# A change to a kernel

A Trainium2 kernel in Tile for eight cores. Each change is traced through the code before it is run; then its result is given, and at the end why.

## The inputs

From the reference program:

~~~python
kernel_name = 'mk_adaln_d1_jaxref_r2_3463e7'
~~~

The reference program's inputs, by name, type and shape, before any split over the cores:

~~~text
L0_attn_x: bfloat16 [4, 2048, 512]
L0_attn_Wq: bfloat16 [512, 512]
L0_attn_bq: bfloat16 [512]
L0_attn_Wk: bfloat16 [512, 512]
L0_attn_bk: bfloat16 [512]
L0_attn_Wv: bfloat16 [512, 512]
L0_attn_bv: bfloat16 [512]
L0_attn_Wo: bfloat16 [512, 512]
L0_attn_bo: bfloat16 [512]
L0_ffn_Wg: bfloat16 [512, 16]
L0_ffn_bg: bfloat16 [16]
L0_ffn_W1: bfloat16 [16, 512, 2048]
L0_ffn_b1: bfloat16 [16, 2048]
L0_ffn_W2: bfloat16 [16, 2048, 512]
L0_ffn_b2: bfloat16 [16, 512]
L0_c: bfloat16 [4, 512]
L0_wmod: bfloat16 [512, 3072]
~~~

## The kernel

This version passes the check below.

~~~python
import concourse.bass as bass
from concourse import mybir
from concourse.bass import IndirectOffsetOnAxis
BF = mybir.dt.bfloat16
F32 = mybir.dt.float32
I32 = mybir.dt.int32
U32 = mybir.dt.uint32
ALU = mybir.AluOpType
ACTF = mybir.ActivationFunctionType
AX = mybir.AxisListType
GROUPS = [list(range(8))]
ROW = 259
SCALE = 1.0 / 32 ** 0.5
EPS = 1e-5
ALL = ("core_a", "core_b", "hbm")
def input_shard_spec():
    return {
        "L0_wmod": (None, ALL),
        "L0_attn_Wk": (None, ALL),
        "L0_attn_Wo": (ALL, None),
        "L0_ffn_W1": (ALL, None, None),
        "L0_ffn_b1": (ALL, None),
        "L0_ffn_W2": (ALL, None, None),
        "L0_ffn_b2": (ALL, None),
    }
def kernel(tc, ins, outs):
    nc = tc.nc
    V, S, G, T, SY = nc.vector, nc.scalar, nc.gpsimd, nc.tensor, nc.sync
    x4 = ins["L0_attn_x"]
    xflat = x4.rearrange("b l d -> (b l) d")
    out = outs[0].rearrange("b l d -> (b l) d")
    pid = nc.partition_id()
    xg = nc.dram_tensor("xg", [8192, ROW], I32)
    def after(later, earlier, why):
        tc.add_manual_dep(
            later.ins, earlier.ins.name,
            mybir.DependencyInfo(mybir.DependencyClass.Sync, mybir.DependencyReason.DATA), reason=why)
    with (
        tc.sbuf_pool(name="const", bufs=1) as cp,
        tc.sbuf_pool(name="wts", bufs=1) as wp,
        tc.psum_pool(name="ps", bufs=1) as ps,
    ):
        att = tc.sbuf_pool(name="att", bufs=2)
        kp = att.__enter__()
        S.preload_act_table_set("natural_log_exp_and_others")
        def early(shape, dt, name):
            return kp.tile(shape, dt, name=name, bufs=1)
        def tp_ps(shape, dt=BF):
            return ps.tile(shape, dt, name="tp", tag="tp", bufs=2)
        def mm_ps(shape, dt=F32):
            return ps.tile(shape, dt, name="mm", tag="mm", bufs=3)
        def sm_ps(shape, dt=F32):
            return ps.tile(shape, dt, name="sm", tag="sm", bufs=2)
        def load(eng, shape, name, src, dt=BF, pool=None):
            t = early(shape, dt, name) if pool is None else pool.tile(shape, dt, name=name)
            eng.dma_start(out=t[:], in_=src)
            return t
        c_sb = load(SY, [4, 512], "c_sb", ins["L0_c"][:, :])
        wm = load(S, [128, 4, 384], "wm", ins["L0_wmod"].rearrange("(t p) f -> p t f", p=128))
        vr = early([40, 128], BF, "vr")
        SY.dma_start(out=vr[32:36, :], in_=ins["L0_attn_bq"].rearrange("(t p) -> t p", p=128))
        SY.dma_start(out=vr[36:40, :], in_=ins["L0_attn_bv"].rearrange("(t p) -> t p", p=128))
        SY.dma_start(out=vr[0:32, :], in_=ins["L0_ffn_b1"].rearrange("e (t p) -> (e t) p", p=128))
        Wko = load(S, [128, 4, 64], "Wko", ins["L0_attn_Wk"].rearrange("(t p) d -> p t d", p=128))
        Wq = load(S, [128, 4, 512], "Wq", ins["L0_attn_Wq"].rearrange("(t p) d -> p t d", p=128))
        Woo = load(SY, [64, 512], "Woo", ins["L0_attn_Wo"][:, :])
        xt = early([128, 8, 512], BF, "xt")
        xv = xflat.rearrange("(j k p) d -> p j k d", k=8, p=128)
        def load_x(lo, hi, dep=None):
            d = SY.dma_start(out=xt[:, lo:hi, :], in_=xv[:, lo:hi, bass.ds(pid, 1), :])
            if dep is not None:
                after(d, dep, "the second half comes behind the modulation")
        load_x(0, 2)
        S_sb = load(SY, [64, 512], "S_sb", x4.rearrange("b (n s) d -> (b n) s d", s=128)[:, 0, :])
        Wv = load(SY, [128, 4, 512], "Wv", ins["L0_attn_Wv"].rearrange("(t p) d -> p t d", p=128))
        load_x(2, 4)
        bo4 = early([4, 512], BF, "bo4")
        Wg = cp.tile([128, 4, 16], BF, name="Wg")
        bg4 = early([4, 16], BF, "bg4")
        b2r = cp.tile([1, 2, 512], BF, name="b2r")
        def late_loads(dep):
            load_x(4, 8, dep)
            SY.dma_start(out=bo4[:], in_=ins["L0_attn_bo"].rearrange("(o d) -> o d", o=1).to_broadcast([4, 512]))
            SY.dma_start(out=Wg[:], in_=ins["L0_ffn_Wg"].rearrange("(t p) e -> p t e", p=128))
            SY.dma_start(out=bg4[:], in_=ins["L0_ffn_bg"].rearrange("(o d) -> o d", o=1).to_broadcast([4, 16]))
            SY.dma_start(out=b2r[:], in_=ins["L0_ffn_b2"].rearrange("(o e) d -> o e d", o=1))
        W1s = [wp.tile([128, 4, 2048], BF, name="W1_%d" % e, bufs=1) for e in range(2)]
        W2s = [wp.tile([128, 16, 512], BF, name="W2_%d" % e, bufs=1) for e in range(2)]
        def load_w1(e, dep):
            for t in range(4):
                d = SY.dma_start(out=W1s[e][:, t, :], in_=ins["L0_ffn_W1"][e, t * 128:(t + 1) * 128, :])
                after(d, dep, "weights come behind the attention's loads")
        def load_w2(e, dep):
            for t in range(4):
                d = SY.dma_start(
                    out=W2s[e][:, t * 4:(t + 1) * 4, :],
                    in_=ins["L0_ffn_W2"][e, t * 512:(t + 1) * 512, :].rearrange("(t p) d -> p t d", p=128))
                after(d, dep, "weights come behind the attention's loads")
        def band(t, pat, lo, width, cm):
            G.affine_select(out=t, in_=t, pattern=pat, compare_op=ALU.is_ge, fill=0.0, base=lo, channel_multiplier=cm)
            G.affine_select(out=t, in_=t, pattern=[[-st, n] for st, n in pat], compare_op=ALU.is_ge, fill=0.0,
                            base=width - 1 - lo, channel_multiplier=-cm)
        ident = cp.tile([128, 128], BF, name="ident")
        identf = cp.tile([128, 128], F32, name="identf")
        with tc.high_priority():
            for one in (ident, identf):
                G.memset(one[:], 1.0)
                G.affine_select(out=one[:], in_=one[:], pattern=[[-1, 128]], compare_op=ALU.is_equal,
                                fill=0.0, base=0, channel_multiplier=1)
        warm = early([128, 512], BF, "warm")
        V.memset(warm[:], 0.0)
        wps = ps.tile([128, 512], F32, name="warmps", tag="ix", bufs=1)
        for i in range(6):
            T.matmul(wps[:], lhsT=warm[:, 0:128], rhs=warm[:], start=True, stop=True)
        triu = cp.tile([128, 128], BF, name="triu")
        G.memset(triu[:], 1.0)
        G.affine_select(out=triu[:], in_=triu[:], pattern=[[1, 128]], compare_op=ALU.is_gt,
                        fill=0.0, base=0, channel_multiplier=-1)
        ones = cp.tile([128, 128], BF, name="ones")
        G.memset(ones[:], 1.0)
        epsb = cp.tile([128, 1], F32, name="epsb")
        G.memset(epsb[:], EPS)
        zer = cp.tile([128, 64], F32, name="zer")
        G.memset(zer[:], 0.0)
        iota_i = cp.tile([128, 128], I32, name="iota_i")
        G.iota(iota_i[:], pattern=[[1, 128]], base=0, channel_multiplier=0)
        selT = cp.tile([4, 4, 128], BF, name="selT")
        G.tensor_copy(selT[:], ident[0:4, 0:4].unsqueeze(2).to_broadcast([4, 4, 128]))
        bsel = cp.tile([4, 64], BF, name="bsel")
        G.memset(bsel[:], 1.0)
        band(bsel[:], [[1, 64]], 0, 16, -16)
        moff = cp.tile([4, 64], BF, name="moff")
        G.tensor_scalar(moff[:], bsel[:], -1.0, 1e30, op0=ALU.add, op1=ALU.mult)
        pid2 = cp.tile([128, 2], I32, name="pid2")
        V.tensor_copy(pid2[:], iota_i[:, bass.ds(pid * 2, 2)])
        own = cp.tile([64, 8, 1], BF, name="own")
        V.tensor_copy(own[:], ident[0:64, 0:64].rearrange("p (j k) -> p j k", k=8)[:, :, bass.ds(pid, 1)])
        selh = cp.tile([64, 8, 128], BF, name="selh")
        prow_i = cp.tile([128, 1], I32, name="prow_i")
        G.iota(prow_i[:], pattern=[[0, 1]], base=1, channel_multiplier=1)
        prow = cp.tile([128, 1], F32, name="prow")
        G.tensor_copy(prow[:], prow_i[:])
        blkf = cp.tile([128, 64], BF, name="blkf")
        G.tensor_copy(blkf[:], iota_i[:, 0:64])
        shift = cp.tile([32, 4, 128], BF, name="shift")
        G.memset(shift[:], 1.0)
        G.affine_select(out=shift[:], in_=shift[:], pattern=[[-32, 4], [1, 128]], compare_op=ALU.is_equal,
                        fill=0.0, base=0, channel_multiplier=-1)
        ET = mybir.EngineType
        order = tc.manual_schedule(engines={ET.PE, ET.DVE, ET.Activation, ET.Pool})
        order.__enter__()
        def rstd_of(dst, var, n, P=128):
            lnv = kp.tile([P, n], F32, name="lnv%d" % n, bufs=4)
            S.activation(lnv[:], var, ACTF.Ln, bias=epsb[0:P, :])
            S.activation(dst, lnv[:], ACTF.Exp, scale=-0.5)
        Mb = early([128, 8, 5, 64], BF, "Mb")
        Nb = early([128, 8, 5, 64], BF, "Nb")
        Mloc = early([128, 5, 64], BF, "Mloc")
        Nloc = early([128, 5, 64], BF, "Nloc")
        G.memset(Mloc[:, 4, :], 0.0)
        G.memset(Nloc[:, 4, :], 0.0)
        mod = early([4, 8, 384], F32, "mod")
        mymod = early([4, 384], F32, "mymod")
        cc0 = tc.collective(replica_groups=GROUPS, shared_outs=[mod[:], Mb[:], Nb[:]], sems=3)
        cc = cc0.__enter__()
        modf = mod[:].rearrange("p a b -> p (a b)")
        def mrow(i):
            return modf[:, i * 512:(i + 1) * 512]
        cps0 = sm_ps([128, 4, 4], BF)
        for t in range(4):
            T.transpose(cps0[:, t, :], c_sb[:, t * 128:(t + 1) * 128], ident[0:4, 0:4])
        es = early([128, 4, 4], F32, "es")
        S.activation(es[:], cps0[:], ACTF.Exp, scale=-1.0)
        V.tensor_scalar(es[:], es[:], 1.0, None, op0=ALU.add)
        V.reciprocal(es[:], es[:])
        sT = early([128, 4, 4], F32, "sT")
        V.tensor_tensor(sT[:], es[:], cps0[:], op=ALU.mult)
        shi = early([128, 4, 4], BF, "shi")
        V.tensor_copy(shi[:], sT[:])
        slo = early([128, 4, 4], BF, "slo")
        V.tensor_tensor(slo[:], sT[:], shi[:], op=ALU.subtract)
        vps = tp_ps([128, 40])
        T.transpose(vps[:], vr[:], ident[0:40, 0:40])
        vcol = cp.tile([128, 40], F32, name="vcol")
        S.copy(vcol[:], vps[:])
        b4 = cp.tile([128, 8, 4], BF, name="b4")
        V.tensor_copy(b4[:], vcol[:, 32:40].unsqueeze(2).to_broadcast([128, 8, 4]))
        mps = mm_ps([4, 384])
        for i, st in enumerate((shi, slo)):
            for t in range(4):
                T.matmul(mps[:], lhsT=st[:, t, :], rhs=wm[:, t, :], start=(i == 0 and t == 0), stop=(i == 1 and t == 3))
        S.copy(mymod[:], mps[:])
        inc_mod = cc.remote_dma_broadcast_einops(mod[:], mymod[:], remote_sem=cc.sems[0], repeat="R p f -> S p R f")
        def product(dst, full, own, bias, loc, sem):
            p = mm_ps([128, 5, 64])
            for it in range(4):
                for et in range(4):
                    T.matmul(p[:, it, :], lhsT=full[:, et, it * 128:(it + 1) * 128], rhs=own[:, et, :], start=et == 0, stop=et == 3)
            for et in range(4):
                T.matmul(p[0:4, 4, :], lhsT=b4[:, bias + et, :], rhs=own[:, et, :], start=et == 0, stop=et == 3)
            S.copy(loc[:, 0:4, :], p[:, 0:4, :])
            last = S.copy(loc[0:4, 4, :], p[0:4, 4, :])
            return cc.remote_dma_broadcast_einops(
                dst[:].rearrange("p r a b -> p r (a b)"), loc[:].rearrange("p a b -> p (a b)"),
                remote_sem=sem, repeat="R p f -> S p R f"), last
        inc_m, _ = product(Mb, Wq, Wko, 0, Mloc, cc.sems[1])
        wop = tp_ps([128, 4, 64])
        for et in range(4):
            T.transpose(wop[:, et, :], Woo[:, et * 128:(et + 1) * 128], ident[0:64, 0:64])
        WoTo = early([128, 4, 64], BF, "WoTo")
        mvs = early([128, 8, 2], F32, "mvs")
        rs1 = early([128, 8], F32, "rs1")
        xhs = {}
        hT = early([128, 4, 8, 128], BF, "hT")
        def ln1_stats(j):
            st = kp.tile([128, 6], F32, name="st", bufs=4)
            V.bn_stats(st[:], xt[:, j, :])
            V.bn_aggr(mvs[:, j, :], st[:])
        def ln1_xh(j, eng):
            xhs[j] = kp.tile([128, 512], BF, name="xh", bufs=6)
            eng.tensor_scalar(xhs[j][:], xt[:, j, :], mvs[:, j, 0:1], rs1[:, j:j + 1], op0=ALU.subtract, op1=ALU.mult)
        def ln1_t(j):
            p = tp_ps([128, 4, 128])
            for t in range(4):
                T.transpose(p[:, t, :], xhs[j][:, t * 128:(t + 1) * 128], ident[:])
            return p
        def ln1_h(j, eng, p=None):
            b = j // 2
            p = ln1_t(j) if p is None else p
            for t in range(4):
                sc, bi = ca1[:, t, b:b + 1], cols[:, 0, t, b:b + 1]
                if eng is S or (eng is None and t < 2):
                    S.activation(hT[:, t, j, :], p[:, t, :], ACTF.Identity, bias=bi, scale=sc)
                else:
                    V.tensor_scalar(hT[:, t, j, :], p[:, t, :], sc, bi, op0=ALU.mult, op1=ALU.add)
        cols = cp.tile([128, 4, 4, 4], F32, name="cols")
        ca1 = cp.tile([128, 4, 4], F32, name="ca1")
        cb1 = cp.tile([128, 4, 4], F32, name="cb1")
        sbT = cp.tile([128, 4, 4], BF, name="sbT")
        gab = early([4, 512], BF, "gab")
        def mod_cols():
            ps_ = sm_ps([128, 4, 4, 4])
            for k, i in enumerate((0, 1, 3, 4)):
                for t in range(4):
                    T.transpose(ps_[:, k, t, :], modf[:, i * 512 + t * 128:i * 512 + (t + 1) * 128], identf[0:4, 0:4])
            V.tensor_copy(cols[:], ps_[:])
        def pair_rstd(j):
            rstd_of(rs1[:, j:j + 2], mvs[:, j:j + 2, 1], 2)
        ln1_stats(0)
        ln1_stats(1)
        V.tensor_copy(WoTo[:], wop[:])
        stS = kp.tile([64, 6], F32, name="stS")
        V.bn_stats(stS[:], S_sb[:])
        mvS = kp.tile([64, 2], F32, name="mvS")
        V.bn_aggr(mvS[:], stS[:])
        pair_rstd(0)
        rsS = kp.tile([64, 1], F32, name="rsS")
        rstd_of(rsS[:], mvS[:, 1:2], 1, 64)
        ln1_xh(0, V)
        ln1_xh(1, V)
        V.tensor_scalar(S_sb[:], S_sb[:], mvS[:, 0:1], rsS[:], op0=ALU.subtract, op1=ALU.mult)
        inc_n, _ = product(Nb, Wv, WoTo, 4, Nloc, cc.sems[2])
        t0, t1 = ln1_t(0), ln1_t(1)
        ln1_stats(2)
        G.tensor_copy(selh[:], own[:].to_broadcast([64, 8, 128]))
        cc.wait_inc(cc.sems[0], inc_mod, acquire=[mod[:]])
        mod_cols()
        V.tensor_scalar(ca1[:], cols[:, 1, :, :], 1.0, None, op0=ALU.add)
        pS = sm_ps([128, 4, 64], BF)
        for t in range(4):
            T.transpose(pS[:, t, :], S_sb[:, t * 128:(t + 1) * 128], ident[0:64, 0:64])
        ln1_h(0, V, t0)
        ln1_h(1, S, t1)
        hST = early([128, 4, 64], BF, "hST")
        hSf = early([128, 4, 4, 16], F32, "hSf")
        V.tensor_tensor(hSf[:], pS[:].rearrange("p t (b n) -> p t b n", b=4),
                        ca1[:].unsqueeze(3).to_broadcast([128, 4, 4, 16]), op=ALU.mult)
        V.tensor_tensor(hST[:].rearrange("p t (b n) -> p t b n", b=4), hSf[:],
                        cols[:, 0, :, :].unsqueeze(3).to_broadcast([128, 4, 4, 16]), op=ALU.add)
        tab = cp.tile([4, 3, 512], BF, name="tab")
        G.tensor_scalar(tab[:, 0, :], mrow(4), 1.0, None, op0=ALU.add)
        G.tensor_copy(tab[:, 1, :], mrow(3))
        up, dn, ge = (kp.tile([4, 512], F32, name=n, bufs=1) for n in ("gup", "gdn", "gge"))
        G.tensor_scalar(up[:], mrow(5), 0.25, None, op0=ALU.max)
        G.tensor_scalar(dn[:], mrow(5), -0.25, None, op0=ALU.min)
        G.tensor_scalar(ge[:], mrow(5), 0.0, None, op0=ALU.is_ge)
        G.tensor_tensor(up[:], up[:], dn[:], op=ALU.subtract)
        G.tensor_tensor(up[:], up[:], ge[:], op=ALU.mult)
        G.tensor_tensor(tab[:, 2, :], up[:], dn[:], op=ALU.add)
        for i in range(7):
            T.matmul(wps[:], lhsT=warm[:, 0:128], rhs=warm[:], start=True, stop=True)
        cc.wait_inc(cc.sems[1], inc_m, acquire=[Mb[:]])
        M = early([128, 4, 512], BF, "M")
        M4 = M[:].rearrange("p a (r b) -> p a r b", r=8)
        Mv = Mb[:].rearrange("p r a b -> p a r b")
        kbr = early([1, 512], BF, "kbr")
        V.tensor_copy(kbr[:].rearrange("p (r b) -> p r b", r=8), Mb[0:1, :, 4, :])
        S.copy(M4[:, :, 6:8, :], Mv[:, 0:4, 6:8, :])
        got_m = V.tensor_copy(M4[:, :, 0:6, :], Mv[:, 0:4, 0:6, :])
        late_loads(got_m)
        load_w1(0, got_m)
        sg = kp.tile([4, 512], F32, name="sg", bufs=1)
        mg = kp.tile([4, 512], F32, name="mg", bufs=1)
        S.activation(mg[:], mrow(2), ACTF.Abs, scale=2.0)
        kps = sm_ps([128, 4, 2], BF)
        for jt in range(4):
            T.transpose(kps[:, jt, 0:1], kbr[:, jt * 128:(jt + 1) * 128], ident[0:1, 0:1])
        kb = cp.tile([128, 4], F32, name="kb")
        V.tensor_scalar(kb[:], kps[:, :, 0], SCALE, None, op0=ALU.mult)
        qTs = {}
        def q_half(p, b, half, k):
            if half == 0 and k == 0:
                qTs[b] = kp.tile([128, 4, 256], BF, name="qT", bufs=3)
            jt = 2 * half + k
            for it in range(4):
                T.matmul(p[:, k, :], lhsT=M[:, it, jt * 128:(jt + 1) * 128],
                         rhs=hT[:, it, 2 * b:2 * b + 2, :].rearrange("p a s -> p (a s)"), start=it == 0, stop=it == 3)
        def q_out(p, b, half):
            for k in range(2):
                jt = 2 * half + k
                S.activation(qTs[b][:, jt, :], p[:, k, :], ACTF.Identity, bias=kb[:, jt:jt + 1], scale=SCALE)
        def make_q(b, half):
            p = mm_ps([128, 2, 256])
            q_half(p, b, half, 0)
            q_half(p, b, half, 1)
            q_out(p, b, half)
        def softmax_a(sc, P, n, tag):
            nb = kp.tile([P, 1], F32, name="nb" + tag)
            V.tensor_reduce(nb[:], sc, axis=AX.X, op=ALU.max, negate=True)
            sm = kp.tile([P, 1], F32, name="smm" + tag)
            ex = kp.tile([P, n], F32, name="ex" + tag)
            S.activation(ex[:], sc, ACTF.Exp, bias=nb[:], accum_out=sm[:])
            return ex, sm
        def softmax_b(dst, ex, sm):
            V.reciprocal(sm[:], sm[:])
            V.tensor_scalar(dst, ex[:], sm[:], None, op0=ALU.mult)
        qsp = sm_ps([128, 4, 64])
        for jt in range(4):
            for it in range(4):
                T.matmul(qsp[:, jt, :], lhsT=M[:, it, jt * 128:(jt + 1) * 128], rhs=hST[:, it, :], start=it == 0, stop=it == 3)
        ln1_stats(3)
        pair_rstd(2)
        qS = early([128, 4, 64], BF, "qS")
        V.scalar_tensor_tensor(qS[:], qsp[:], SCALE, kb[:].unsqueeze(2).to_broadcast([128, 4, 64]), op0=ALU.mult, op1=ALU.add)
        make_q(0, 0)
        gps = sm_ps([64, 64])
        for it in range(4):
            T.matmul(gps[:], lhsT=qS[:, it, :], rhs=hST[:, it, :], start=it == 0, stop=False)
        T.matmul(gps[:], lhsT=bsel[:], rhs=moff[:], start=False, stop=True)
        ln1_xh(2, V)
        ln1_xh(3, V)
        V.tensor_scalar(sg[:], mrow(2), 0.0, -0.5, op0=ALU.is_ge, op1=ALU.add)
        V.scalar_tensor_tensor(gab[:], mg[:], 0.5, sg[:], op0=ALU.max, op1=ALU.mult)
        ag = early([64, 64], BF, "ag")
        exg, smg = softmax_a(gps[:], 64, 64, "g")
        make_q(0, 1)
        softmax_b(ag[:], exg, smg)
        t2 = ln1_t(2)
        gbcs = []
        def gate_rows(b):
            p = mm_ps([128, 512])
            T.matmul(p[:], lhsT=selT[:, b, :], rhs=gab[:], start=True, stop=True)
            gbc = early([128, 512], BF, "gbc%d" % b)
            if b == 0:
                V.tensor_copy(gbc[:], p[:])
            else:
                S.copy(gbc[:], p[:])
            gbcs.append(gbc)
        t3 = ln1_t(3)
        g8 = mm_ps([64, 512])
        T.matmul(g8[:], lhsT=bsel[:], rhs=gab[:], start=True, stop=True)
        ga8 = early([64, 512], BF, "ga8")
        cc.wait_inc(cc.sems[2], inc_n, acquire=[Nb[:]])
        cc0.__exit__(None, None, None)
        live = [dict() for _ in range(8)]
        def scores(a):
            d = live[a]
            ba, s = divmod(a, 2)
            sc = sm_ps([128, 128])
            for it in range(4):
                T.matmul(sc[:], lhsT=qTs[ba][:, it, s * 128:(s + 1) * 128], rhs=hT[:, it, a, :], start=it == 0, stop=it == 3)
            d["ex"], d["sm"] = softmax_a(sc[:], 128, 128, "a")
        gate_rows(0)
        scores(0)
        rrow = early([4, 512], BF, "rrow")
        V.scalar_tensor_tensor(rrow[:].rearrange("p (r a) -> p r a", r=8), Nb[0:4, :, 4, :], 2.0,
                               bo4[:].rearrange("p (r a) -> p r a", r=8), op0=ALU.mult, op1=ALU.add)
        vsp = mm_ps([64, 512])
        for it in range(4):
            T.matmul(vsp[:], lhsT=hST[:, it, :], rhs=Nb[:, :, it, :], start=it == 0, stop=it == 3)
        S.copy(ga8[:], g8[:])
        agp = sm_ps([64, 64], BF)
        T.transpose(agp[:], ag[:], ident[0:64, 0:64])
        agT = early([64, 64], BF, "agT")
        V.tensor_copy(agT[:], agp[:])
        vS = early([64, 512], BF, "vS")
        S.copy(vS[:], vsp[:])
        ln1_h(2, V, t2)
        ln1_h(3, S, t3)
        R = early([64, 512], BF, "R")
        def head_rows():
            rp8 = mm_ps([64, 512])
            T.matmul(rp8[:], lhsT=bsel[:], rhs=rrow[:], start=True, stop=False)
            T.matmul(rp8[:], lhsT=agT[:], rhs=vS[:], start=False, stop=True)
            V.tensor_tensor(R[:], rp8[:], ga8[:], op=ALU.mult)
        lhi = cp.tile([4, 16], BF, name="lhi")
        llo = cp.tile([4, 16], BF, name="llo")
        WgB = cp.tile([128, 4, 4, 16], BF, name="WgB")
        def second_rows():
            V.tensor_scalar(cb1[:], cols[:, 3, :, :], 1.0, None, op0=ALU.add)
            V.tensor_copy(sbT[:], cols[:, 2, :, :])
            lps = sm_ps([4, 16])
            for it in range(4):
                T.matmul(lps[:], lhsT=sbT[:, it, :], rhs=Wg[:, it, :], start=it == 0, stop=it == 3)
            for b in range(4):
                V.tensor_tensor(WgB[:, b, :, :], Wg[:], cb1[:, :, b:b + 1].to_broadcast([128, 4, 16]), op=ALU.mult)
            lrow = cp.tile([4, 16], F32, name="lrow")
            V.tensor_tensor(lrow[:], lps[:], bg4[:], op=ALU.add)
            V.tensor_copy(lhi[:], lrow[:])
            V.tensor_tensor(llo[:], lrow[:], lhi[:], op=ALU.subtract)
        xr = cp.tile([128, 8, ROW], I32, name="xr")
        Ejs = [cp.tile([128, 8], U32, name="E%d" % j) for j in range(8)]
        mk = cp.tile([128, 2, 64], BF, name="mk")
        cum = cp.tile([128, 2, 65], BF, name="cum")
        G.memset(cum[:], 0.0)
        slots = cp.tile([32, 64], F32, name="slots")
        G.memset(slots[:], 0.0)
        metas = [xr[:, j, 256:259].bitcast(F32) for j in range(8)]
        x1s = [xr[:, j, 0:256].bitcast(BF) for j in range(8)]
        def tick(t):
            a = t if t < 8 else None
            b = t - 1 if 0 <= t - 1 < 8 else None
            c = t - 2 if 0 <= t - 2 < 8 else None
            e = t + 4 if t < 4 else None
            if a is not None:
                d = live[a]
                ba = a // 2
                if a > 0:
                    scores(a)
            if c is not None:
                xh2T = kp.tile([128, 4, 128], BF, name="xh2T")
                p = tp_ps([128, 4, 128])
                for q in range(4):
                    T.transpose(p[:, q, :], live[c]["xh2"][:, q * 128:(q + 1) * 128], ident[:])
                S.copy(xh2T[:], p[:])
            if t in ROUTES:
                route_mask(*ROUTES[t])
            if b is not None:
                st = kp.tile([128, 6], F32, name="st", bufs=4)
                V.bn_stats(st[:], x1s[b])
                V.bn_aggr(metas[b][:, 0:2], st[:])
            if a is not None:
                vp = mm_ps([128, 512])
                for it in range(4):
                    T.matmul(vp[:], lhsT=hT[:, it, a, :], rhs=Nb[:, :, it, :], start=it == 0, stop=it == 3)
                at = kp.tile([128, 128], BF, name="at")
                softmax_b(at[:], d["ex"], d["sm"])
            if b is not None:
                rstd_of(metas[b][:, 1:2], metas[b][:, 1:2], 1)
            if t == 0:
                head_rows()
            if a is not None:
                v = kp.tile([128, 512], BF, name="v")
                V.tensor_tensor(v[:], vp[:], gbcs[ba][:], op=ALU.mult)
            if e is not None:
                ln1_stats(e)
                rstd_of(rs1[:, e:e + 1], mvs[:, e, 1:2], 1)
            if t < 6:
                qp = mm_ps([128, 2, 256])
                q_half(qp, t // 2 + 1, t % 2, 0)
            if c is not None:
                lp = sm_ps([128, 16])
                for q in range(4):
                    T.matmul(lp[:], lhsT=xh2T[:, q, :], rhs=WgB[:, c // 2, q, :], start=q == 0, stop=False)
                T.matmul(lp[:], lhsT=selT[:, c // 2, :], rhs=lhi[:], start=False, stop=False)
                T.matmul(lp[:], lhsT=selT[:, c // 2, :], rhs=llo[:], start=False, stop=True)
            if a is not None:
                p = tp_ps([128, 128])
                T.transpose(p[:], at[:], ident[:])
                atT = kp.tile([128, 128], BF, name="atT")
                S.copy(atT[:], p[:])
            if b is not None:
                live[b]["xh2"] = kp.tile([128, 512], BF, name="xh2", bufs=3)
                V.tensor_scalar(live[b]["xh2"][:], x1s[b], metas[b][:, 0:1], metas[b][:, 1:2], op0=ALU.subtract, op1=ALU.mult)
            if e is not None:
                ln1_xh(e, V)
            if c is not None:
                m8 = kp.tile([128, 8], F32, name="m8")
                i8 = kp.tile([128, 8], U32, name="i8", bufs=3)
                V.max_with_indices(m8[:], i8[:], lp[:])
                nm = kp.tile([128, 1], F32, name="nm")
                V.tensor_scalar(nm[:], m8[:, 0:1], -1.0, None, op0=ALU.mult)
                ex2 = kp.tile([128, 16], F32, name="ex2")
                sm2 = kp.tile([128, 1], F32, name="sm2")
                S.activation(ex2[:], lp[:], ACTF.Exp, bias=nm[:], accum_out=sm2[:])
                live[c]["inc"] = cc.remote_dma_broadcast_einops(
                    Ejs[c][:], i8[:, 0:1], remote_sem=cc.sems[c], repeat="R p f -> S p (R f)")
            if t < 6:
                q_half(qp, t // 2 + 1, t % 2, 1)
                q_out(qp, t // 2 + 1, t % 2)
            if c is not None:
                V.reciprocal(metas[c][:, 2:3], sm2[:])
                live[c]["incx"] = cc.remote_dma_broadcast_einops(
                    xg[c * 1024:(c + 1) * 1024, :], xr[:, c, :], remote_sem=cc.sems[8 + c], repeat="R p f -> S (R p) f")
            if t in ROUTES:
                route_keys(*ROUTES[t])
            if a is not None:
                op = mm_ps([128, 512])
                T.matmul(op[:], lhsT=ident[:], rhs=xt[:, a, :], start=True, stop=False)
                T.matmul(op[:], lhsT=selh[:, a, :], rhs=R[:], start=False, stop=False)
                T.matmul(op[:], lhsT=atT[:], rhs=v[:], start=False, stop=True)
            if e is not None:
                te = ln1_t(e)
            if a is not None:
                S.copy(x1s[a], op[:])
            if e is not None:
                ln1_h(e, None, te)
            if t == 0:
                second_rows()
            if t in (1, 3, 5):
                gate_rows((t + 1) // 2)
            if t - 1 in ROUTES:
                route_slots(*ROUTES[t - 1])
            if t >= 5:
                arrive(t - 5)
        ROUTES = {5: (0, 2), 7: (2, 2), 9: (4, 2), 10: (6, 1), 11: (7, 1)}
        def route_mask(j, n):
            w, bl = 8 * n, slice(8 * j, 8 * (j + n))
            for k in range(n):
                cc.wait_inc(cc.sems[j + k], live[j + k]["inc"], acquire=[Ejs[j + k][:]])
                live[j]["seen"] = V.tensor_tensor(
                    mk[:, :, 8 * (j + k):8 * (j + k + 1)], Ejs[j + k][:].unsqueeze(1).to_broadcast([128, 2, 8]),
                    pid2[:].unsqueeze(2).to_broadcast([128, 2, 8]), op=ALU.is_equal)
            for e in range(2):
                V.tensor_tensor_scan(cum[:, e, 8 * j + 1:8 * j + w + 1], mk[:, e, bl], zer[:, 0:w],
                                     cum[:, e, 8 * j:8 * j + 1], op0=ALU.add, op1=ALU.add)
            rp = ps.tile([128, 2, w], F32, name="rp%d" % n, tag="ix", bufs=1)
            T.matmul(rp[:], lhsT=triu[:], rhs=mk[:, :, bl], start=True, stop=False)
            T.matmul(rp[:], lhsT=ones[:], rhs=cum[:, :, bl], start=False, stop=True)
            live[j]["pos"] = rp
        def route_keys(j, n):
            w, bl = 8 * n, slice(8 * j, 8 * (j + n))
            pos = live[j]["pos"]
            def rt(shape, dt, name):
                return kp.tile(shape, dt, name="%s%d" % (name, n), bufs=1 if n == 2 else 2)
            ok = rt([128, 2, w], F32, "ok")
            V.scalar_tensor_tensor(ok[:], pos[:], 512.0, mk[:, :, bl], op0=ALU.is_lt, op1=ALU.mult)
            k0 = rt([128, w], F32, "k0")
            V.scalar_tensor_tensor(k0[:], pos[:, 0, :], 1.0, ok[:, 0, :], op0=ALU.add, op1=ALU.mult)
            k1 = rt([128, w], F32, "k1")
            V.scalar_tensor_tensor(k1[:], pos[:, 1, :], 513.0, ok[:, 1, :], op0=ALU.add, op1=ALU.mult)
            ki = rt([128, w], I32, "ki")
            V.scalar_tensor_tensor(ki[:], k0[:], -1.0, k1[:], op0=ALU.add, op1=ALU.add)
            hi = rt([128, w], I32, "hi")
            V.tensor_scalar(hi[:], ki[:], 5, None, op0=ALU.arith_shift_right)
            lo = rt([128, w], I32, "lo")
            V.tensor_scalar(lo[:], ki[:], 31, None, op0=ALU.bitwise_and)
            iob = iota_i[:, 0:32].unsqueeze(1).to_broadcast([128, w, 32])
            oh = rt([128, w, 32], BF, "oh")
            V.tensor_tensor(oh[:], hi[:].unsqueeze(2).to_broadcast([128, w, 32]), iob, op=ALU.is_equal)
            Bm = rt([128, w, 2, 32], BF, "Bm")
            S.activation(Bm[:, :, 0, :], oh[:], ACTF.Copy, scale=prow[:])
            A = rt([128, w, 32], BF, "A")
            V.tensor_tensor(A[:], lo[:].unsqueeze(2).to_broadcast([128, w, 32]), iob, op=ALU.is_equal)
            eng = V if n == 1 else G
            eng.tensor_tensor(Bm[:, :, 1, :], oh[:], blkf[:, bl].unsqueeze(2).to_broadcast([128, w, 32]), op=ALU.mult)
            live[j]["A"], live[j]["B"] = A, Bm
        def route_slots(j, n):
            A, Bm = live[j]["A"], live[j]["B"]
            ips = ps.tile([32, 64], F32, name="ips", tag="ix", bufs=1)
            for i in range(8 * n):
                T.matmul(ips[:], lhsT=A[:, i, :], rhs=Bm[:, i, :, :].rearrange("p a h -> p (a h)"), start=i == 0, stop=i == 8 * n - 1)
            V.tensor_tensor(slots[:], slots[:], ips[:], op=ALU.add)
        def arrive(j):
            xgj = xg[j * 1024:(j + 1) * 1024, :]
            cc.wait_inc(cc.sems[8 + j], live[j]["incx"], acquire=[xgj])
        def base(c, behind):
            rows = slice(c * 256, (c + 1) * 256)
            d = SY.dma_start(out=out[rows, :], in_=xg[rows, 0:256].bitcast(BF), cond=(pid == 0))
            if behind is not None:
                after(d, behind, "base rows come behind the exchange")
        with tc.collective(replica_groups=GROUPS, shared_outs=[xg[:, :]] + [e[:] for e in Ejs], sems=16) as cc:
            for t in range(13):
                tick(t)
            load_w2(0, live[7]["seen"])
            order.__exit__(None, None, None)
        slb = cp.tile([32, 2, 8, 4], BF, name="slb")
        V.tensor_copy(slb[:], slots[:].rearrange("p (v q h) -> p v q h", v=2, h=4))
        ip2 = sm_ps([128, 2, 8])
        for h in range(4):
            T.matmul(ip2[:], lhsT=shift[:, h, :], rhs=slb[:, :, :, h], start=h == 0, stop=h == 3)
        ipv = cp.tile([128, 2, 8], F32, name="ipv")
        V.tensor_copy(ipv[:], ip2[:])
        idp = cp.tile([128, 8], F32, name="idp")
        V.scalar_tensor_tensor(idp[:], ipv[:, 1, :], 128.0, ipv[:, 0, :], op0=ALU.mult, op1=ALU.add)
        bad = cp.tile([128, 8], F32, name="bad")
        V.tensor_scalar(bad[:], idp[:], 0.5, 16384.0, op0=ALU.is_lt, op1=ALU.mult)
        idx = cp.tile([128, 8], I32, name="idx")
        V.scalar_tensor_tensor(idx[:], idp[:], -1.0, bad[:], op0=ALU.add, op1=ALU.add)
        att.__exit__(None, None, None)
        late = tc.sbuf_pool(name="late", bufs=2, reuse_waits="tile")
        kp = late.__enter__()
        gts = []
        for q in range(8):
            gt = kp.tile([128, ROW], I32, name="gt%d" % q, bufs=1)
            G.memset(gt[:], 0)
            gts.append(gt)
        for q in range(8):
            gath = G.indirect_dma_start(out=gts[q][:], out_offset=None, in_=xg[:, :],
                                        in_offset=IndirectOffsetOnAxis(ap=idx[:, q:q + 1], axis=0),
                                        bounds_check=8191, oob_is_err=False)
        for c in range(32):
            base(c, gath)
        load_w1(1, gath)
        load_w2(1, gath)
        bti = cp.tile([128, 8], I32, name="bti")
        V.tensor_scalar(bti[:], idx[:], 11, None, op0=ALU.arith_shift_right)
        ohb = cp.tile([128, 8, 4], BF, name="ohb")
        V.tensor_tensor(ohb[:], bti[:].unsqueeze(2).to_broadcast([128, 8, 4]),
                        iota_i[:, 0:4].unsqueeze(1).to_broadcast([128, 8, 4]), op=ALU.is_equal)
        obp = tp_ps([4, 8, 128])
        for q in range(8):
            T.transpose(obp[:, q, :], ohb[:, q, :], ident[:])
        obT = cp.tile([4, 8, 128], BF, name="obT")
        V.tensor_copy(obT[:], obp[:])
        idall = kp.tile([128, 8, 8], I32, name="idall", bufs=1)
        yas = [kp.tile([128, 8, 512], BF, name="ya%d" % q, bufs=1) for q in range(8)]
        def prep(q):
            meta = gts[q][:, 256:259].bitcast(F32)
            xq = kp.tile([128, 512], BF, name="xq")
            V.tensor_scalar(xq[:], gts[q][:, 0:256].bitcast(BF), meta[:, 0:1], meta[:, 1:2], op0=ALU.subtract, op1=ALU.mult)
            pc = sm_ps([128, 512])
            T.matmul(pc[:], lhsT=obT[:, q, :], rhs=tab[:, 0, :], start=True, stop=True)
            h1 = kp.tile([128, 512], F32, name="h1")
            V.tensor_tensor(h1[:], xq[:], pc[:], op=ALU.mult)
            pb = sm_ps([128, 512])
            T.matmul(pb[:], lhsT=obT[:, q, :], rhs=tab[:, 1, :], start=True, stop=True)
            h2 = kp.tile([128, 512], BF, name="h2")
            V.tensor_tensor(h2[:], h1[:], pb[:], op=ALU.add)
            p = tp_ps([128, 4, 128])
            for t in range(4):
                T.transpose(p[:, t, :], h2[:, t * 128:(t + 1) * 128], ident[:])
            hT = kp.tile([128, 4, 128], BF, name="hT", bufs=3)
            S.copy(hT[:], p[:])
            pg = sm_ps([128, 512])
            T.matmul(pg[:], lhsT=obT[:, q, :], rhs=tab[:, 2, :], start=True, stop=True)
            gbt = kp.tile([128, 512], BF, name="gbt", bufs=3)
            S.copy(gbt[:], pg[:])
            return hT, gbt
        with tc.collective(replica_groups=GROUPS, shared_outs=[idall[:]] + [y[:] for y in yas], sems=8) as cc:
            nxt = prep(0)
            for q in range(8):
                e, i = divmod(q, 4)
                hT, gbt = nxt
                if q < 7:
                    nxt = prep(q + 1)
                aT = kp.tile([128, 16, 128], BF, name="aT")
                for hg in range(4):
                    p = mm_ps([128, 4, 128])
                    for h in range(4):
                        ht = hg * 4 + h
                        for t in range(4):
                            T.matmul(p[:, h, :], lhsT=W1s[e][:, t, ht * 128:(ht + 1) * 128], rhs=hT[:, t, :], start=t == 0, stop=t == 3)
                    for h in range(4):
                        ht = hg * 4 + h
                        bcol = vcol[:, e * 16 + ht:e * 16 + ht + 1]
                        if h % 2:
                            S.activation(aT[:, ht, :], p[:, h, :], ACTF.Relu, bias=bcol)
                        else:
                            V.tensor_scalar(aT[:, ht, :], p[:, h, :], bcol, 0.0, op0=ALU.add, op1=ALU.max)
                p = mm_ps([128, 512])
                for ht in range(16):
                    T.matmul(p[:], lhsT=aT[:, ht, :], rhs=W2s[e][:, ht, :], start=ht == 0, stop=False)
                T.matmul(p[:], lhsT=ones[0:1, :], rhs=b2r[:, e, :], start=False, stop=True)
                meta = gts[q][:, 256:259].bitcast(F32)
                y1 = kp.tile([128, 512], F32, name="y1")
                V.scalar_tensor_tensor(y1[:], p[:], meta[:, 2:3], gbt[:], op0=ALU.mult, op1=ALU.mult)
                y2 = kp.tile([128, 512], BF, name="y2")
                V.tensor_tensor(y2[:], y1[:], gts[q][:, 0:256].bitcast(BF), op=ALU.add)
                inc = 0
                if q == 0:
                    inc += cc.remote_dma_broadcast_einops(idall[:], idx[:], remote_sem=cc.sems[0], repeat="R p f -> S p R f")
                inc += cc.remote_dma_broadcast_einops(yas[q][:], y2[:], remote_sem=cc.sems[q], repeat="R p f -> S p R f")
                cc.wait_inc(cc.sems[q], inc, acquire=[yas[q][:]] + ([idall[:]] if q == 0 else []))
                for r in range(8):
                    sc_i = G.indirect_dma_start(out=out[:, :], out_offset=IndirectOffsetOnAxis(ap=idall[:, r, q:q + 1], axis=0),
                                                in_=yas[q][:, r, :], in_offset=None, bounds_check=8191, oob_is_err=False)
                    tc.declare_no_dep(sc_i.ins, group="sc", reason="rows of distinct tokens")
                    tc.add_to_no_dep_group("sc", sc_i.ins)
        late.__exit__(None, None, None)
~~~

## The check

Each version is built for the chip and then run in the instruction-level simulator with its race detector on. The run must end, and the outputs must be finite and agree with the reference within bounds. A version can fail by a data race, a semaphore race, a deadlock, NaN or inf, wrong values, a read of memory that it has not written, or a refusal by the build. The simulator fills memory that was never written with NaN and refuses most reads of bytes that still belong to an earlier tile. Tile gives a tile its slot at its first write; tiles of one tag take their slots in the order in which the code first writes them, while other ready work may be reordered; a deadlock over slots is found when the kernel is built.

## Change 1, to the kernel above

~~~diff
--- before.py
+++ after.py
@@ -224,15 +224,16 @@
             for t in range(4):
                 T.transpose(p[:, t, :], xhs[j][:, t * 128:(t + 1) * 128], ident[:])
             return p
-        def ln1_h(j, eng, p=None):
+        def ln1_part(j, eng, p, ts):
             b = j // 2
-            p = ln1_t(j) if p is None else p
-            for t in range(4):
+            for t in ts:
                 sc, bi = ca1[:, t, b:b + 1], cols[:, 0, t, b:b + 1]
-                if eng is S or (eng is None and t < 2):
+                if eng is S:
                     S.activation(hT[:, t, j, :], p[:, t, :], ACTF.Identity, bias=bi, scale=sc)
                 else:
                     V.tensor_scalar(hT[:, t, j, :], p[:, t, :], sc, bi, op0=ALU.mult, op1=ALU.add)
+        def ln1_h(j, eng, p=None):
+            ln1_part(j, eng, p, range(4))
         cols = cp.tile([128, 4, 4, 4], F32, name="cols")
         ca1 = cp.tile([128, 4, 4], F32, name="ca1")
         cb1 = cp.tile([128, 4, 4], F32, name="cb1")
@@ -287,6 +288,11 @@
         G.tensor_tensor(up[:], up[:], dn[:], op=ALU.subtract)
         G.tensor_tensor(up[:], up[:], ge[:], op=ALU.mult)
         G.tensor_tensor(tab[:, 2, :], up[:], dn[:], op=ALU.add)
+        WgB = cp.tile([128, 4, 4, 16], BF, name="WgB")
+        G.tensor_scalar(cb1[:], cols[:, 3, :, :], 1.0, None, op0=ALU.add)
+        G.tensor_copy(sbT[:], cols[:, 2, :, :])
+        for b in range(4):
+            G.tensor_tensor(WgB[:, b, :, :], Wg[:], cb1[:, :, b:b + 1].to_broadcast([128, 4, 16]), op=ALU.mult)
         for i in range(7):
             T.matmul(wps[:], lhsT=warm[:, 0:128], rhs=warm[:], start=True, stop=True)
         cc.wait_inc(cc.sems[1], inc_m, acquire=[Mb[:]])
@@ -299,6 +305,8 @@
         got_m = V.tensor_copy(M4[:, :, 0:6, :], Mv[:, 0:4, 0:6, :])
         late_loads(got_m)
         load_w1(0, got_m)
+        load_w2(0, got_m)
+        load_w1(1, got_m)
         sg = kp.tile([4, 512], F32, name="sg", bufs=1)
         mg = kp.tile([4, 512], F32, name="mg", bufs=1)
         S.activation(mg[:], mrow(2), ACTF.Abs, scale=2.0)
@@ -373,6 +381,9 @@
         cc.wait_inc(cc.sems[2], inc_n, acquire=[Nb[:]])
         cc0.__exit__(None, None, None)
         live = [dict() for _ in range(8)]
+        def late_stats(e):
+            ln1_stats(e)
+            rstd_of(rs1[:, e:e + 1], mvs[:, e, 1:2], 1)
         def scores(a):
             d = live[a]
             ba, s = divmod(a, 2)
@@ -397,6 +408,7 @@
         S.copy(vS[:], vsp[:])
         ln1_h(2, V, t2)
         ln1_h(3, S, t3)
+        late_stats(4)
         R = early([64, 512], BF, "R")
         def head_rows():
             rp8 = mm_ps([64, 512])
@@ -405,15 +417,10 @@
             V.tensor_tensor(R[:], rp8[:], ga8[:], op=ALU.mult)
         lhi = cp.tile([4, 16], BF, name="lhi")
         llo = cp.tile([4, 16], BF, name="llo")
-        WgB = cp.tile([128, 4, 4, 16], BF, name="WgB")
-        def second_rows():
-            V.tensor_scalar(cb1[:], cols[:, 3, :, :], 1.0, None, op0=ALU.add)
-            V.tensor_copy(sbT[:], cols[:, 2, :, :])
+        def gate_bias():
             lps = sm_ps([4, 16])
             for it in range(4):
                 T.matmul(lps[:], lhsT=sbT[:, it, :], rhs=Wg[:, it, :], start=it == 0, stop=it == 3)
-            for b in range(4):
-                V.tensor_tensor(WgB[:, b, :, :], Wg[:], cb1[:, :, b:b + 1].to_broadcast([128, 4, 16]), op=ALU.mult)
             lrow = cp.tile([4, 16], F32, name="lrow")
             V.tensor_tensor(lrow[:], lps[:], bg4[:], op=ALU.add)
             V.tensor_copy(lhi[:], lrow[:])
@@ -437,34 +444,37 @@
                 ba = a // 2
                 if a > 0:
                     scores(a)
+            if t == 1:
+                gate_bias()
+            if t - 2 in ROUTES:
+                route_slots(*ROUTES[t - 2])
+            if t in ROUTES:
+                route_mask(*ROUTES[t])
             if c is not None:
                 xh2T = kp.tile([128, 4, 128], BF, name="xh2T")
                 p = tp_ps([128, 4, 128])
                 for q in range(4):
                     T.transpose(p[:, q, :], live[c]["xh2"][:, q * 128:(q + 1) * 128], ident[:])
                 S.copy(xh2T[:], p[:])
-            if t in ROUTES:
-                route_mask(*ROUTES[t])
             if b is not None:
                 st = kp.tile([128, 6], F32, name="st", bufs=4)
                 V.bn_stats(st[:], x1s[b])
                 V.bn_aggr(metas[b][:, 0:2], st[:])
+                rstd_of(metas[b][:, 1:2], metas[b][:, 1:2], 1)
             if a is not None:
+                at = kp.tile([128, 128], BF, name="at")
+                softmax_b(at[:], d["ex"], d["sm"])
                 vp = mm_ps([128, 512])
                 for it in range(4):
                     T.matmul(vp[:], lhsT=hT[:, it, a, :], rhs=Nb[:, :, it, :], start=it == 0, stop=it == 3)
-                at = kp.tile([128, 128], BF, name="at")
-                softmax_b(at[:], d["ex"], d["sm"])
-            if b is not None:
-                rstd_of(metas[b][:, 1:2], metas[b][:, 1:2], 1)
             if t == 0:
                 head_rows()
-            if a is not None:
-                v = kp.tile([128, 512], BF, name="v")
-                V.tensor_tensor(v[:], vp[:], gbcs[ba][:], op=ALU.mult)
             if e is not None:
-                ln1_stats(e)
-                rstd_of(rs1[:, e:e + 1], mvs[:, e, 1:2], 1)
+                ln1_xh(e, V)
+                te = ln1_t(e)
+                ln1_part(e, S, te, (0, 1))
+            if t - 1 in ROUTES:
+                route_hots(*ROUTES[t - 1])
             if t < 6:
                 qp = mm_ps([128, 2, 256])
                 q_half(qp, t // 2 + 1, t % 2, 0)
@@ -479,11 +489,10 @@
                 T.transpose(p[:], at[:], ident[:])
                 atT = kp.tile([128, 128], BF, name="atT")
                 S.copy(atT[:], p[:])
-            if b is not None:
-                live[b]["xh2"] = kp.tile([128, 512], BF, name="xh2", bufs=3)
-                V.tensor_scalar(live[b]["xh2"][:], x1s[b], metas[b][:, 0:1], metas[b][:, 1:2], op0=ALU.subtract, op1=ALU.mult)
+                v = kp.tile([128, 512], BF, name="v")
+                V.tensor_tensor(v[:], vp[:], gbcs[ba][:], op=ALU.mult)
             if e is not None:
-                ln1_xh(e, V)
+                ln1_part(e, V, te, (2, 3))
             if c is not None:
                 m8 = kp.tile([128, 8], F32, name="m8")
                 i8 = kp.tile([128, 8], U32, name="i8", bufs=3)
@@ -495,13 +504,18 @@
                 S.activation(ex2[:], lp[:], ACTF.Exp, bias=nm[:], accum_out=sm2[:])
                 live[c]["inc"] = cc.remote_dma_broadcast_einops(
                     Ejs[c][:], i8[:, 0:1], remote_sem=cc.sems[c], repeat="R p f -> S p (R f)")
+            if c == 7:
+                send_rows(6)
+            if b is not None:
+                live[b]["xh2"] = kp.tile([128, 512], BF, name="xh2", bufs=3)
+                V.tensor_scalar(live[b]["xh2"][:], x1s[b], metas[b][:, 0:1], metas[b][:, 1:2], op0=ALU.subtract, op1=ALU.mult)
             if t < 6:
                 q_half(qp, t // 2 + 1, t % 2, 1)
                 q_out(qp, t // 2 + 1, t % 2)
             if c is not None:
                 V.reciprocal(metas[c][:, 2:3], sm2[:])
-                live[c]["incx"] = cc.remote_dma_broadcast_einops(
-                    xg[c * 1024:(c + 1) * 1024, :], xr[:, c, :], remote_sem=cc.sems[8 + c], repeat="R p f -> S (R p) f")
+                if c != 6:
+                    send_rows(c)
             if t in ROUTES:
                 route_keys(*ROUTES[t])
             if a is not None:
@@ -509,21 +523,26 @@
                 T.matmul(op[:], lhsT=ident[:], rhs=xt[:, a, :], start=True, stop=False)
                 T.matmul(op[:], lhsT=selh[:, a, :], rhs=R[:], start=False, stop=False)
                 T.matmul(op[:], lhsT=atT[:], rhs=v[:], start=False, stop=True)
-            if e is not None:
-                te = ln1_t(e)
-            if a is not None:
                 S.copy(x1s[a], op[:])
-            if e is not None:
-                ln1_h(e, None, te)
-            if t == 0:
-                second_rows()
+            if e is not None and e < 7:
+                late_stats(e + 1)
             if t in (1, 3, 5):
                 gate_rows((t + 1) // 2)
             if t - 1 in ROUTES:
-                route_slots(*ROUTES[t - 1])
+                route_late(*ROUTES[t - 1])
+            if t in LAST:
+                g = LAST[t]
+                for step in (route_mask, route_keys, route_hots, route_late, route_slots):
+                    step(*g)
             if t >= 5:
                 arrive(t - 5)
-        ROUTES = {5: (0, 2), 7: (2, 2), 9: (4, 2), 10: (6, 1), 11: (7, 1)}
+                if t < 10:
+                    base(4 * (t - 5), None)
+        LAST = {9: (6, 1), 10: (7, 1)}
+        def send_rows(c):
+            live[c]["incx"] = cc.remote_dma_broadcast_einops(
+                xg[c * 1024:(c + 1) * 1024, :], xr[:, c, :], remote_sem=cc.sems[8 + c], repeat="R p f -> S (R p) f")
+        ROUTES = {5: (0, 2), 7: (2, 2), 8: (4, 2)}
         def route_mask(j, n):
             w, bl = 8 * n, slice(8 * j, 8 * (j + n))
             for k in range(n):
@@ -555,16 +574,23 @@
             V.tensor_scalar(hi[:], ki[:], 5, None, op0=ALU.arith_shift_right)
             lo = rt([128, w], I32, "lo")
             V.tensor_scalar(lo[:], ki[:], 31, None, op0=ALU.bitwise_and)
+            live[j]["hl"] = hi, lo
+        def route_hots(j, n):
+            w, bl = 8 * n, slice(8 * j, 8 * (j + n))
+            hi, lo = live[j]["hl"]
+            def rt(shape, dt, name):
+                return kp.tile(shape, dt, name="%s%d" % (name, n), bufs=1 if n == 2 else 2)
             iob = iota_i[:, 0:32].unsqueeze(1).to_broadcast([128, w, 32])
             oh = rt([128, w, 32], BF, "oh")
             V.tensor_tensor(oh[:], hi[:].unsqueeze(2).to_broadcast([128, w, 32]), iob, op=ALU.is_equal)
             Bm = rt([128, w, 2, 32], BF, "Bm")
-            S.activation(Bm[:, :, 0, :], oh[:], ACTF.Copy, scale=prow[:])
             A = rt([128, w, 32], BF, "A")
             V.tensor_tensor(A[:], lo[:].unsqueeze(2).to_broadcast([128, w, 32]), iob, op=ALU.is_equal)
             eng = V if n == 1 else G
             eng.tensor_tensor(Bm[:, :, 1, :], oh[:], blkf[:, bl].unsqueeze(2).to_broadcast([128, w, 32]), op=ALU.mult)
-            live[j]["A"], live[j]["B"] = A, Bm
+            live[j]["A"], live[j]["B"], live[j]["oh"] = A, Bm, oh
+        def route_late(j, n):
+            S.activation(live[j]["B"][:, :, 0, :], live[j]["oh"][:], ACTF.Copy, scale=prow[:])
         def route_slots(j, n):
             A, Bm = live[j]["A"], live[j]["B"]
             ips = ps.tile([32, 64], F32, name="ips", tag="ix", bufs=1)
@@ -582,7 +608,6 @@
         with tc.collective(replica_groups=GROUPS, shared_outs=[xg[:, :]] + [e[:] for e in Ejs], sems=16) as cc:
             for t in range(13):
                 tick(t)
-            load_w2(0, live[7]["seen"])
             order.__exit__(None, None, None)
         slb = cp.tile([32, 2, 8, 4], BF, name="slb")
         V.tensor_copy(slb[:], slots[:].rearrange("p (v q h) -> p v q h", v=2, h=4))
@@ -610,8 +635,8 @@
                                         in_offset=IndirectOffsetOnAxis(ap=idx[:, q:q + 1], axis=0),
                                         bounds_check=8191, oob_is_err=False)
         for c in range(32):
-            base(c, gath)
-        load_w1(1, gath)
+            if c % 4 or c > 16:
+                base(c, gath)
         load_w2(1, gath)
         bti = cp.tile([128, 8], I32, name="bti")
         V.tensor_scalar(bti[:], idx[:], 11, None, op0=ALU.arith_shift_right)
~~~

### Trace

1. The hunks, in the diff's order.
 - `ln1_h` splits into `ln1_part(j, eng, p, ts)`. It touches hT, ca1, cols and tag "tp".
 - After `tab[:, 2, :]`, new Pool work writes cb1, sbT and WgB, reading cols and Wg.
 - After `load_w1(0, got_m)`: `load_w2(0, got_m)` and `load_w1(1, got_m)`, touching W2s[0] and W1s[1].
 - `late_stats`, with a call for block 4 (xt, mvs, rs1).
 - `second_rows` becomes `gate_bias` (tag "sm", lhi, llo).
 - `tick` is reordered: tags "tp", "mm", "sm", "ix"; v, at, xh2.
 - `send_rows`, `LAST`, new ROUTES (sems 0-15).
 - `route_hots` and `route_late` are cut out of `route_keys` (hi, lo, oh, A, Bm).
 - `base` is called five times inside `tick`; the tail loop is filtered. Old `load_w2(0, ...)` and `load_w1(1, gath)` go.

2. `ln1_part`. `ln1_h(j, eng, p=None)` now passes p straight through, so p=None would fail. The remaining calls are `ln1_h(0, V, t0)`, `ln1_h(1, S, t1)`, `ln1_h(2, V, t2)` and `ln1_h(3, S, t3)`, all with a tile. The calls in `tick` pass te with (0, 1) on S and (2, 3) on V, which together cover t = 0..3. Closed by those calls.

3. New Pool work, engine legality. `G.tensor_scalar(cb1[:], cols[:, 3, :, :], ...)` reads cols, a tile of cp in SBUF, filled by `V.tensor_copy(cols[:], ps_[:])` in `mod_cols()`, which is called earlier. `sbT` is likewise SBUF. No operand lies in PSUM, so the Trainium skill's rule that GpSimd cannot touch PSUM is kept. cb1 and sbT are declared before `mod_cols`, and WgB at the new place.

4. New Pool work, who writes Wg? The line is `G.tensor_tensor(WgB[:, b, :, :], Wg[:], cb1[:, :, b:b + 1]..., op=ALU.mult)`. The tile is made early by `Wg = cp.tile([128, 4, 16], BF, name="Wg")`, but that line moves no data. The only write is `SY.dma_start(out=Wg[:], in_=ins["L0_ffn_Wg"]...)`, and it stands inside the body of `late_loads(dep)`. A `def` runs nothing, so the position of the call decides.

5. Position of that call. After the new block the code continues with the seven `wps` matmuls, `cc.wait_inc(cc.sems[1], ...)`, `S.copy(M4[:, :, 6:8, :], ...)`, `got_m = V.tensor_copy(...)`, and only then `late_loads(got_m)`. That is the sole call. The four multiplies for b = 0..3 are therefore traced before any write of Wg exists.
 Could Tile order the DMA first? Dependencies come from access history as instructions are traced: a read followed by a write gives a write-after-read edge, so the DMA is made to wait for the multiplies, not the reverse. Pool is also under `tc.manual_schedule(engines={ET.PE, ET.DVE, ET.Activation, ET.Pool})`, so its code order stands.
 Could `cp` having bufs=1 put earlier data there? The tile has no earlier contents under that name, and a tile gets its slot only at its first write, which at this read has not happened. In the old code the same read sat in `second_rows`, called at t = 0 of `tick`, after `late_loads`; the move crossed the load. All four multiplies read 128 x 4 x 16 bf16 elements never written. This holds on every schedule and every core.

6. Weight loads. W2s[0] and W1s[1] belong to `wp`, which stays open with one buffer per name, and have no earlier user. Issuing them behind got_m overlaps nothing. All four halves are loaded once: W1 0, W2 0 and W1 1 here, W2 1 after gath. Closed.

7. `late_stats`. Block 4 is called after `ln1_h(3, S, t3)`, and `load_x(4, 8, dep)` was issued at `late_loads`. `late_stats(e + 1)` runs for e = 4, 5, 6, giving 5, 6, 7; each `ln1_xh(e, V)` in the next tick finds its rs1. Closed.

8. PSUM tags in `tick`. At t = 2, "tp" gives p (xh2T), te, p (at). The third takes the first's slot, freed by `S.copy(xh2T[:], p[:])`, which precedes. te is released by `ln1_part(e, V, te, (2, 3))`. At t = 0, "mm" gives vp, rp8, qp, op; op needs a slot freed by vp or rp8, and `V.tensor_tensor(R[:], rp8[:], ga8[:], op=ALU.mult)` and `V.tensor_tensor(v[:], vp[:], ...)` both stand before it. At t = 1, "sm" gives scores, then lps; both are read ahead of later takers. No cycle appears.

9. Routing. ROUTES 5, 7, 8 carry (0,2), (2,2), (4,2); LAST 9, 10 carry (6,1), (7,1). Block 5's inc is made at t = 7, block 6's at t = 8 and block 7's at t = 9, each before its mask. The cum columns run on in order: 0, 16, 32, 48, 56.
 For the bufs=1 tiles: hi/lo of t = 7 are read by `route_hots` at t = 8, which stands before `route_keys` of t = 8. A/Bm of the t = 7 group are written at t = 8 and read by `route_slots` at the head of t = 9, before `route_hots` of the t = 8 group. Tag "ix" has one slot: at t = 7, ips for (0,2) comes before rp of (2,2), and each rp is consumed by `route_keys` before the next ips. Closed.

10. `send_rows`. Block 6 is sent at t = 9 under `c == 7`; its reciprocal ran at t = 8. `arrive(6)` comes at t = 11 and reads `live[6]["incx"]`, by then set. Block 7 goes at t = 9 and arrives at t = 12. Each semaphore 8 + c keeps one increment source.

11. `base`. In tick, t = 5..9 copy c = 0, 4, 8, 12, 16, rows c*256 inside the block that `arrive(t - 5)` has just acquired. The tail takes `c % 4 or c > 16`, so 20, 24 and 28 remain and all 32 pieces are covered once. Closed.

12. Weighing. Steps 2, 3 and 6 to 11 leave nothing. Step 5 stands: WgB is computed from Wg before the only write of Wg, with the resulting edge running the wrong way. The first symptom is expected to be a read of unwritten memory. NaN reaching the gate logits would be its later face, and a refusal over a tile with no slot is a less likely form. The forecast is a failure by reading Wg unwritten.

Verdict before the run: it reads memory that it has not written, or goes out of bounds (chance of passing: 3 in 100).

### Result

The version read memory that it had not written, or went out of bounds.

~~~text
concourse.bass_interp.WorkerFailure: Worker process crashed during simulation: 1 (exit code 1), 2 (exit code 1), 3 (exit code 1), 4 (exit code 1), 5 (exit code 1), 6 (exit code 1), 7 (exit code 1), 8 (exit code 1)
Worker 1 raised RuntimeError: Attempt to read data for sbuf tensor Wg_136 (id: 16) accessed memory that's uninitialized
(The other workers' errors are in this exception's `raised`, and on stderr.)
~~~

## Trying a fix

Step 5 found this fault: the message names sbuf tensor Wg_136 (id: 16) as uninitialized on workers 1 to 8. A repair must put the WgB multiplies behind `late_loads(got_m)`; moving them leaves the order of the loads alone, unlike an earlier Wg load.

~~~diff
--- before.py
+++ after.py
@@ -292,6 +292,4 @@
         G.tensor_scalar(cb1[:], cols[:, 3, :, :], 1.0, None, op0=ALU.add)
         G.tensor_copy(sbT[:], cols[:, 2, :, :])
-        for b in range(4):
-            G.tensor_tensor(WgB[:, b, :, :], Wg[:], cb1[:, :, b:b + 1].to_broadcast([128, 4, 16]), op=ALU.mult)
         for i in range(7):
             T.matmul(wps[:], lhsT=warm[:, 0:128], rhs=warm[:], start=True, stop=True)
@@ -308,4 +306,6 @@
         load_w2(0, got_m)
         load_w1(1, got_m)
+        for b in range(4):
+            G.tensor_tensor(WgB[:, b, :, :], Wg[:], cb1[:, :, b:b + 1].to_broadcast([128, 4, 16]), op=ALU.mult)
         sg = kp.tile([4, 512], F32, name="sg", bufs=1)
         mg = kp.tile([4, 512], F32, name="mg", bufs=1)
~~~

The four multiplies are now traced after the only write of Wg, so each waits for that DMA, and WgB is still complete before its first use at t = 2. Pool waits there on a load that needs only got_m at most, and all sends of the first collective stand earlier, so no cycle appears. No tile is added. The remaining risk is a second fault in the reordered ticks, the routing or the early base copies, which the first failure hid. Chance of passing: 84 in 100.

The patched version passed the check.

The run confirms that the fault was the four multiplies being traced ahead of the load of Wg, and that the rest of the change passes in the simulator; the patched version was not run on a chip. The text before the patch reads too much into the message: it lists workers 1 to 8 as crashed, but prints the error on Wg_136 for worker 1 alone. The patch cures the fault. It gives up only the multiplies' early place on Pool, while cb1 and sbT stay early. Issuing the Wg load before the Pool block is another place to mend, so the "must" before the patch is too strict; no run tested it.

## Why change 1 failed

The rule that decides it is the code's order plus the simulator's check on unwritten bytes: Tile derives dependencies from accesses already traced, so a load traced after a read can only be made to wait for that read. Before the change, the multiplies were protected by their place in `second_rows`, called in `tick` behind the load.

A chip would be harmed too (not run): Pool would multiply whatever bytes lay in that slot, and WgB feeds the gate logits through `rhs=WgB[:, c // 2, q, :]`, so routing would go wrong with no error.

The trace in hindsight. The forecast was right, by the right cause. Steps 4 and 5 decided it, and they hold. Step 8's counts hold as well: at t = 0 tag "mm" is taken by vp, rp8, qp and op, and at t = 1 tag "sm" is taken only by the scores and lps, since c is still None. The patched version keeps the weight loads, routing, `send_rows` and `base` lines that steps 6 to 11 closed, and its pass supports them in the simulator. Step 12's hedge about a refused build over a tile with no slot is settled: the kernel was built and failed in simulation.

To carry over. When instructions are moved to an earlier place, find for each operand the statement that writes it, and check that it still precedes the read. Where the write stands in a helper, the call counts, not the `def`.
